# A change to a kernel

A Trainium2 kernel in raw Bass. Each change is traced through the code before it is run; then its result is given, and at the end why.

## The inputs

From the reference program:

~~~python
kernel_name = 'mk_gnn_resnorm_d4_gnn_r32_2c5299'
~~~

The reference program's inputs, by name, type and shape:

~~~text
x: float32 [3125, 128]
src: int32 [50000]
dst: int32 [50000]
edge_attr_32: float32 [50000, 32]
edge_weight1: float32 [50000, 1]
L0_gnn_gamma: float32 [128]
L0_gnn_beta: float32 [128]
L0_gnn_Wl: float32 [128, 256]
L0_gnn_bl: float32 [256]
L0_gnn_Wr: float32 [128, 256]
L0_gnn_br: float32 [256]
L0_gnn_att: float32 [2, 128]
L0_gnn_res_W: float32 [128, 128]
L0_gnn_bias: float32 [128]
L1_gnn_Wl: float32 [128, 128]
L1_gnn_bl: float32 [128]
L1_gnn_Wr: float32 [128, 128]
L1_gnn_br: float32 [128]
L1_gnn_We: float32 [1, 128]
L1_gnn_att: float32 [128]
L1_gnn_bias_out: float32 [128]
L1_gnn_bn_gamma: float32 [128]
L1_gnn_bn_beta: float32 [128]
L2_gnn_W_lin: float32 [3, 32, 128]
L2_gnn_b_lin: float32 [3, 128]
L2_gnn_W1: float32 [3, 128, 128]
L2_gnn_b1: float32 [3, 128]
L2_gnn_W2: float32 [3, 128, 128]
L2_gnn_b2: float32 [3, 128]
L2_gnn_gamma: float32 [3, 128]
L2_gnn_beta: float32 [3, 128]
L3_gnn_W1: float32 [288, 256]
L3_gnn_b1: float32 [256]
L3_gnn_W2: float32 [256, 256]
L3_gnn_b2: float32 [256]
L3_gnn_W3: float32 [256, 128]
L3_gnn_b3: float32 [128]
L3_gnn_Wn1: float32 [256, 256]
L3_gnn_bn1: float32 [256]
L3_gnn_Wn2: float32 [256, 128]
L3_gnn_bn2: float32 [128]
L3_gnn_gamma: float32 [128]
L3_gnn_beta: float32 [128]
~~~

## The kernel

This version passes the check below. Parts that the changes do not touch are left out, as marked.

~~~python
from contextlib import ExitStack
import numpy as np
import concourse.bass as bass
from concourse import mybir
F32 = mybir.dt.float32
BF16 = mybir.dt.bfloat16
I32 = mybir.dt.int32
ALU = mybir.AluOpType
ACT = mybir.ActivationFunctionType
AX = mybir.AxisListType.X
P = 128
NODES, EDGES, D = 3125, 50000, 128
EDGE_D, HID, HEADS, GINE_LAYERS = 32, 256, 2, 3
NODE_BLOCKS = -(-NODES // P)
CB = 4
CHUNKS = -(-NODE_BLOCKS // CB)
NPAD = NODE_BLOCKS * P
SUBS = 4
GROUP_EDGES = SUBS * P
GROUPS = -(-EDGES // GROUP_EDGES)
ITEMS = GROUPS + NODE_BLOCKS - 1
PAIRS = ITEMS // 2
TILES = GROUPS * SUBS
QUADS = (TILES + NODE_BLOCKS - 1) // SUBS
assert QUADS * SUBS == TILES + NODE_BLOCKS - 1 and QUADS <= P and QUADS % 4 == 0
assert ITEMS % 2 == 0 and ITEMS <= P
# ... lines 27 to 32 stand in the diff
C_WIDTH = C_PART + SUBS
BIASES = [("L0_gnn_gamma", D), ("L0_gnn_beta", D), ("L0_gnn_bl", 2 * D), ("L0_gnn_br", 2 * D),
          ("L0_gnn_bias", D), ("L1_gnn_bl", D), ("L1_gnn_br", D), ("L1_gnn_bias_out", D),
          ("L3_gnn_b1", HID), ("L3_gnn_b2", HID), ("L3_gnn_b3", D), ("L3_gnn_gamma", D),
          ("L3_gnn_beta", D)]
BIAS_AT, at = {}, 0
# ... lines 39 to 54 left out
def build(nc, t):
    with ExitStack() as ctx:
        def sb(name, shape, dt=F32):
            return ctx.enter_context(nc.sbuf_tensor(name, shape, dt))
        def sem(name):
            return ctx.enter_context(nc.semaphore(name))
# ... lines 61 to 63 left out
        table1 = scratch("source_rows_narrow", (NPAD, D))
        rel_rows = scratch("rel_rows", (ITEMS, GROUP_EDGES), BF16)
        weight_rows = scratch("weight_rows", (ITEMS, SPLIT * SPLIT, GROUP_EDGES), BF16)
        group_block = scratch("group_block", (ITEMS, 4), I32)
        quad_rel_rows = scratch("quad_rel_rows", (QUADS, GROUP_EDGES), BF16)
        quad_table = scratch("quad_table", (QUADS, 2 * SUBS), I32)
        consts = sb("consts", [P, C_WIDTH])
        ident = consts[:, C_IDENT:C_IDENT + P]
        iota = consts[:, C_IOTA:C_IOTA + P]
        row = consts[:, C_ROW:C_ROW + 1]
        bias_all = sb("bias_all", [P, BIAS_WIDTH])
        weight_all = sb("weight_all", [P, WEIGHT_WIDTH])
# ... lines 76 to 82 stand in the diff
        col_bn = sb("col_bn", [P, 4])
        edge_w1 = sb("edge_w1", [P, HID])
        we_parts = sb("we_parts", [SPLIT * SPLIT, D], BF16)
        att_b = sb("att_b", [P, 3, P])
        X = sb("X", [P, NODE_BLOCKS, D])
        Y = sb("Y", [P, NODE_BLOCKS, D])
        XT = sb("XT", [P, NPAD])
        TMP = sb("TMP", [P, NODE_BLOCKS, D])
# ... lines 91 to 102 left out
        groups_blocks = sb("groups_blocks", [1, ITEMS, 4], I32)
        group_end = sb("group_end", [1, GROUPS], I32)
        idx_all = sb("idx_all", [P, ITEMS, SUBS], I32)
        rel_all = sb("rel_all", [P, ITEMS, SUBS])
        quad_cols = sb("quad_cols", [QUADS, 2 * SUBS], I32)
        quad_block = sb("quad_block", [QUADS, SUBS])
        quad_shift = sb("quad_shift", [QUADS, SUBS])
# ... lines 110 to 125 stand in the diff
        pm = sb("pm", [P, 2, GROUP_EDGES])
        pt = sb("pt", [P, 2, SUBS, P])
        small = sb("small", [P, 8, 2])
        MI, NEGM, DM = (small[:, k, :] for k in range(3))
        quad_parts = pt[0:1, :, :, :].rearrange("p a j n -> p (a j n)")[:, 0:QUADS * 2 * SUBS].bitcast(I32).rearrange("p (q c) -> p q c", c=2 * SUBS)
        row_mask = sb("row_mask", [P, 1])
# ... lines 132 to 134 left out
        psum = ctx.enter_context(nc.psum_tensor("psum", [P, 8, 512], F32))
        consts_in = sem("consts_in")
        def wait(e, s, value):
            if not (isinstance(value, int) and value <= 0):
                e.wait_ge(s, value)
        def hold(e, *waits):
            waits = [(s, v if isinstance(v, int) else e.snap(e.to_reg(v))) for s, v in waits]
            e.wait_ge(consts_in, 16)
            for s, v in waits:
                wait(e, s, v)
        def place(quad, m, layer):
            return m % 2, layer * PAIRS + 2 * quad + m // 2, m, layer * -(-(ITEMS - m) // 4) + quad
        def in_order(e, body, layer=0):
            for i in range(5):
                body(i, *place(i // 4, i % 4, layer))
            with e.Fori(0, (ITEMS - 6) // 4) as k:
# ... lines 151 to 156 left out
            def step(i, *places):
                front(i, *places[0])
                if len(places) > 2:
                    tail(i - 2, *places[2])
                if len(places) > 1:
                    back(i - 1, *places[1])
                mid(i, *places[0])
# ... lines 164 to 189 left out
        row_prepared, row_var, row_sd, row_counted, row_normed, row_turned, row_copied, row_made, row_staged, row_stored = (sem(f"row_{k}") for k in (
            "prepared", "var", "sd", "counted", "normed", "turned", "copied", "made", "staged", "stored"))
        row_calls, row_steps, row_units, row_unmade = [0], [0], [0], [0]
        def rows_to_tables(rows, normed, xt, width, w_src, b_src, dram, stage, chunk_in=None, chunk_prep=None,
# ... lines 194 to 210 left out
            with nc.Block() as block:
# ... lines 212 to 225 left out
                def _(v):
                    def step(ins):
                        row_steps[0] += 1
                        ins.then_inc(row_prepared, 1)
                        v.wait_ge(row_prepared, row_steps[0])
# ... lines 231 to 248 left out
                    def add_bias(c):
                        a, n = c * CB, BLOCKS_OF[c]
                        if w_src is None:
                            v.wait_ge(row_normed, base + c + 1)
                            v.tensor_tensor(stage[:, a:a + n, :], normed[:, a:a + n, :],
                                            b_src.unsqueeze(1).broadcast_to([P, n, width]), ALU.add).then_inc(row_staged, 1)
                            return
                        for k in range(units_of[c]):
                            u, m = first_unit[c] + k, min(per, n - k * per)
                            v.wait_ge(row_made, u - unmade + 1)
                            v.tensor_tensor(stage[:, a + k * per:a + k * per + m, :],
                                            bank(u)[:, 0:m * width].rearrange("p (b w) -> p b w", w=width),
                                            b_src.unsqueeze(1).broadcast_to([P, m, width]), ALU.add).then_inc(row_staged, 1)
# ... lines 262 to 317 left out
                def _(e):
                    def turn(c):
                        e.wait_ge(row_normed, base + c + 1)
                        wait(e, row_copied, base + c - 1 if c >= 2 else 0)
# ... lines 322 to 350 left out
        xr_made, xr_first, xr_rest, xr_second, xr_third = (sem(f"xr_{k}") for k in ("made", "first", "rest", "second", "third"))
# ... lines 352 to 412 left out
        x_in = [sem(f"x_in{c}") for c in range(CHUNKS)]
        weight_split, weight_stored, rel_stored = sem("weight_split"), sem("weight_stored"), sem("rel_stored")
        weight_parts = [TMP[0:ITEMS, 4 + 2 * k:6 + 2 * k, :].rearrange("p b d -> p (b d)").bitcast(BF16) for k in range(SPLIT)]
        bias_split = [sem("bias0_split"), sem("bias1_split")]
        def split_bias(pool, name, at):
# ... lines 418 to 422 left out
            def step(ins):
                count[0] += 1
                ins.then_inc(s, 1)
                pool.wait_ge(s, count[0])
# ... lines 427 to 429 left out
                if k < SPLIT - 1:
                    step(pool.tensor_tensor(rest, rest, part, ALU.subtract))
            step(pool.tensor_scalar(total, parts[0], pick[:, 0:1], None, ALU.mult))
            for k in range(1, SPLIT):
                step(pool.tensor_scalar(rest, parts[k], pick[:, k:k + 1], None, ALU.mult))
# ... lines 435 to 440 stand in the diff
            dve = sem("setup_dve")
            block_stored = sem("block_stored")
            rows_in = sem("rows_in")
            pe = sem("setup_pe")
            ready = sem("setup_rows")
            last_i = TMP[0:ITEMS, 0, 0:GROUPS].bitcast(I32)
            gb_f = TMP[0:ITEMS, 1, 0:4]
            gb_i = TMP[0:ITEMS, 2, 0:4].bitcast(I32)
            last_f = vs[0:ITEMS, 0, 0:GROUPS]
            ew_i = TMP[0:ITEMS, 12:16, :].rearrange("p b d -> p (b d)")
            dst_i = lk[0:ITEMS, 0, :].bitcast(I32)
            src_i = lk[0:ITEMS, 1, :].bitcast(I32)
# ... lines 453 to 459 left out
            def sp_also(sp):
                sp.dma_start(consts[:, :], t["consts"]).then_inc(consts_in, 16)
                sp.dma_start(last_i, t["dst_last"].broadcast_to([ITEMS, GROUPS])).then_inc(last_in, 16)
                rows = t["x"].rearrange("(b p) d -> p b d", p=P)
                for c in range(CHUNKS):
                    sp.dma_start(X[:, c * CB:c * CB + BLOCKS_OF[c], :], rows[:, c * CB:c * CB + BLOCKS_OF[c], :]).then_inc(x_in[c], 16)
                sp.wait_ge(dve, 10)
                sp.dma_start(group_block, gb_i).then_inc(block_stored, 16)
                sp.wait_ge(block_stored, 16)
                sp.dma_start(groups_blocks[:, :, :], group_block.unsqueeze(0)).then_inc(loads, 16)
            def act_first(a):
                wa = WEIGHT_AT["L1_gnn_Wl"][0]
                a.dma_start(cols[:, :], t["cols"]).then_inc(cols_in, 16)
                a.wait_ge(x_in[3], 16)
                a.dma_start(weight_all[:, 0:wa], t["weights"][:, 0:wa]).then_inc(weights_in, 16)
                a.dma_start(bias_all[:, :], t["biases"]).then_inc(bias_in, 16)
                a.dma_start(we_f, t["we"].broadcast_to([SPLIT * SPLIT, D])).then_inc(loads, 16)
# ... lines 477 to 485 stand in the diff
                for rows, out in ((t["dst"], dst_i), (t["src"], src_i), (t["edge_weight"], ew_i)):
                    pool.indirect_dma_start(
                        out=out, out_offset=None, in_=rows,
                        in_offset=bass.IndirectOffsetOnAxis(ap=gb_i[:, 0:1], axis=0)).then_inc(rows_in, 16)
                pool.wait_ge(rows_in, 48)
                n = [0]
                def step(ins, s=ready, count=n):
                    count[0] += 1
                    ins.then_inc(s, 1)
                    pool.wait_ge(s, count[0])
# ... lines 496 to 501 left out
                pool.wait_ge(loads, 8 * 16)
# ... lines 503 to 510 left out
                for k in range(1, SPLIT):
                    step(pool.tensor_scalar(we_f, we_p[k], pick[:, k:k + 1], None, ALU.mult), weight_split, m)
                    step(pool.tensor_tensor(we_s, we_s, we_f, ALU.add), weight_split, m)
# ... lines 514 to 517 left out
            def dve_first(v, _):
                n = [0]
                def step(ins):
                    n[0] += 1
                    ins.then_inc(dve, 1)
                    v.wait_ge(dve, n[0])
# ... lines 524 to 529 left out
                step(v.scalar_tensor_tensor(last_f, last_f, float(NODE_BLOCKS - 1),
                                            iota[0:ITEMS, 0:GROUPS], ALU.min, ALU.add))
                step(v.tensor_scalar(group_end[:, :], last_f[0:1, :], 1.0, None, ALU.add))
                step(v.tensor_scalar(last_f, last_f, row[0:ITEMS, :], None, ALU.is_lt))
                step(v.tensor_reduce(gb_f[:, 0:1], last_f, AX, ALU.add))
                step(v.tensor_tensor(gb_f[:, 1:2], row[0:ITEMS, :], gb_f[:, 0:1], ALU.subtract))
                v.memset(gb_i[:, 3:4], 0)
# ... lines 537 to 543 stand in the diff
                for k in range(3):
                    v.tensor_copy(att_b[:, k, :], cols[:, k:k + 1].broadcast_to([P, P]))
                v.tensor_copy(groups_blocks[:, 2:ITEMS, 3], groups_blocks[:, 0:ITEMS - 2, 2])
                v.wait_ge(pe, 1)
                v.tensor_copy(idx_all[:, :, :].rearrange("p i j -> p j i"), psum[:, 1, :].rearrange("p (j i) -> p j i", j=SUBS)[:, :, 0:ITEMS])
                v.tensor_copy(rel_all[:, :, :].rearrange("p i j -> p j i"), psum[:, 0, :].rearrange("p (j i) -> p j i", j=SUBS)[:, :, 0:ITEMS])
            def skip(e, c):
                if c >= 2:
                    e.wait_ge(skip_taken, 2 * (c - 1))
                for k in range(BLOCKS_OF[c]):
                    b = c * CB + k
                    last = e.matmul(psum[:, 6 + c % 2, k * D:(k + 1) * D], XT[:, b * P:(b + 1) * P], weight("L0_gnn_res_W"), start=True, stop=True)
                last.then_inc(skipped, 1)
            def take_skip(v, _, c):
# ... lines 558 to 560 left out
                v.scalar_tensor_tensor(y, X[:, a:a + n, :], 2.0, psum[:, 6 + c % 2, 0:n * D].rearrange("p (b d) -> p b d", d=D),
                                       ALU.mult, ALU.add).then_inc(skip_taken, 1)
                v.wait_ge(skip_taken, 2 * c + 1)
                v.tensor_tensor(y, y, bias("L0_gnn_bias").unsqueeze(1).broadcast_to([P, n, D]), ALU.add).then_inc(skip_taken, 1)
# ... lines 565 to 579 left out
        rel_in = [sem(f"rel_in{s}") for s in range(2)]
        gathered = [sem(f"gathered{s}") for s in range(4)]
        gat_sems = [sem(f"gat_{k}") for k in (
            "cleared", "hot_t_done", "negs", "g_ready", "g_copied", "v_ready", "v_added", "leaked", "s_ready", "s_masked", "neg_max_new", "max_step",
            "max_done", "p_ready", "scl_ready", "pt_ready", "pt_copied", "o_ready", "acc_done")]
        def gat_edges(number, heads, dram, att, with_weight, target, sp_head=None, dve_head=None):
# ... lines 586 to 588 left out
            w_in = [sem(f"{name}_w_in{s}") for s in range(2)] if with_weight else []
# ... lines 590 to 596 left out
            O = [psum[:, 6 + h, 0:D] for h in range(heads)]
            def block_of(e, i):
                return e.value_load(groups_blocks[0:1, bass.ds(i, 1), 2], min_val=0, max_val=NODE_BLOCKS - 1)
            with nc.Block() as block:
                @block.sync
                def _(sp):
                    def item(i, s, turn, s4, turn4):
                        hold(sp, (hot_t_done, before + i - 1), (negs, before + i - 1))
                        sp.dma_start(rel[:, s, :], rel_rows[bass.ds(i, 1), :].broadcast_to([P, GROUP_EDGES])).then_inc(rel_in[s], 16)
                        if with_weight:
                            hold(sp, (v_ready, before_h + heads * (i - 1)))
                            sp.dma_start(wrow[:, s, :], weight_rows[bass.ds(i, 1), :]).then_inc(w_in[s], 16)
# ... lines 609 to 619 left out
                def _(pool):
                    for i in range(ITEMS):
                        wait(pool, o_ready, before_h + heads * (i - 3))
                        for j in range(SUBS):
                            pool.indirect_dma_start(
                                out=gath[:, i % 4, j, 0:width], out_offset=None, in_=dram,
                                in_offset=bass.IndirectOffsetOnAxis(ap=idx_all[:, i, j:j + 1], axis=0)).then_inc(gathered[i % 4], 16)
                @block.tensor
                def _(e):
                    def front(i, s, turn, s4, turn4):
                        e.wait_ge(gathered[s4], 16 * SUBS * (turn4 + 1))
                        for h in range(heads):
                            wait(e, pt_copied, before_h + heads * (i - 2) + h + 1)
# ... lines 633 to 657 left out
                    def tail(i, s, turn, s4, turn4):
                        wait(e, acc_done, before + i)
# ... lines 660 to 668 left out
                def _(a):
                    def front(i, s, turn, s4, turn4):
                        for h in range(heads):
                            wait(a, leaked, before_h + heads * (i - 1) + h + 1)
                            a.wait_ge(g_ready, before_h + heads * i + h + 1)
                            a.activation(vs[:, h, :], T[h], ACT.Copy).then_inc(g_copied, 1)
                    def mask(i, s, turn):
                        a.wait_ge(rel_in[s], 16 * (turn + 1))
                        wait(a, s_masked, before_h + heads * (i - 1))
# ... lines 678 to 681 left out
                    def back(i, s, turn, s4, turn4):
                        a.wait_ge(neg_max_new, before + i + 1)
                        wait(a, acc_done, before + i - 1)
# ... lines 685 to 689 left out
                        for h in range(heads):
                            a.wait_ge(pt_ready, before_h + heads * i + h + 1)
                            wait(a, o_ready, before_h + heads * i)
# ... lines 693 to 697 left out
                def _(v):
# ... lines 699 to 705 left out
                    def make_hot_t(i, s, turn):
                        v.wait_ge(rel_in[s], 16 * (turn + 1))
                        wait(v, v_ready, before_h + heads * (i - 1))
                        v.tensor_scalar(hot_t[:, s, :], rel[:, s, :], row, None, ALU.is_equal).then_inc(hot_t_done, 1)
                    def read_blocks(i):
                        if isinstance(i, int) and i < 2:
                            blocks["item"] = block_of(v, i)
                        else:
                            _, (blocks["item"], blocks["tail"]) = nc.values_load_multi_w_load_instructions(
                                groups_blocks[0:1, bass.ds(i, 1), 2:4], engines=(mybir.EngineType.DVE,),
                                min_val=0, max_val=NODE_BLOCKS - 1)
                    def front(i, s, turn, s4, turn4):
                        for h in range(heads):
                            wait(v, s_ready, before_h + heads * (i - 1) + h + 1)
                            v.wait_ge(v_ready, before_h + heads * i + h + 1)
                            v.wait_ge(g_copied, before_h + heads * i + h + 1)
                            v.tensor_tensor(vs[:, h, :], V[h], vs[:, h, :], ALU.add).then_inc(v_added, 1)
# ... lines 723 to 725 left out
                            v.scalar_tensor_tensor(lk[:, h, :], vs[:, h, :], 0.2, vs[:, h, :], ALU.mult, ALU.max).then_inc(leaked, 1)
                        if not (isinstance(i, int) and i == ITEMS - 1):
                            make_hot_t(i + 1, 1 - s, turn + s)
                    def mid(i, s, turn, s4, turn4):
# ... lines 730 to 735 left out
                        old = neg_max[:, bass.ds(b, 1), 0:heads].rearrange("p a h -> p (a h)")
                        new = NEGM[:, 0:heads]
                        v.wait_ge(s_masked, before_h + heads * (i + 1))
                        wait(v, max_done, before + i)
                        v.scalar_tensor_tensor(new, MI[:, 0:heads], -1.0, old, ALU.mult, ALU.min).then_inc(neg_max_new, 1)
                        v.wait_ge(neg_max_new, before + i + 1)
                        wait(v, scl_ready, before + i)
                        v.tensor_tensor(DM[:, 0:heads], new, old, ALU.subtract).then_inc(max_step, 1)
                        hold(v, (max_step, before + i + 1))
                        v.tensor_copy(old, new).then_inc(max_done, 1)
                    def tail(i, s, turn, s4, turn4):
# ... lines 747 to 749 left out
                        wait(v, acc_done, before + i)
                        for h in range(heads):
                            v.wait_ge(o_ready, before_h + heads * i + h + 1)
                            a_h = acc[:, bass.ds(b, 1), h, :].rearrange("p a d -> p (a d)")
                            z_h = zsum[:, bass.ds(b, 1), h:h + 1].rearrange("p a h -> p (a h)")
                            v.scalar_tensor_tensor(a_h, a_h, SCL[s][:, h:h + 1], O[h], ALU.mult, ALU.add)
                            last = v.scalar_tensor_tensor(z_h, z_h, SCL[s][:, h:h + 1], ZI[s][:, h:h + 1], ALU.mult, ALU.add)
                        last.then_inc(acc_done, 1)
                    blocks = {}
                    make_hot_t(0, 0, number * PAIRS)
# ... lines 760 to 768 stand in the diff
        def block_of(e, i):
            return e.value_load(groups_blocks[0:1, bass.ds(i, 1), 2], min_val=0, max_val=NODE_BLOCKS - 1)
        def gine_edges(layer):
# ... lines 772 to 831 stand in the diff
                        e.wait_ge(gi["msg"], n + 1)
                        e.wait_ge(gi["hot_done"], n + 1)
                        e.wait_ge(gi["acc_done"], n)
                        for j in range(SUBS):
                            last = e.matmul(O[s], pm[:, s, j * P:(j + 1) * P], hot[:, s, j, :], start=(j == 0), stop=(j == SUBS - 1))
                        last.then_inc(gi["o_ready"], 1)
                    walk(e, front, back, layer=layer)
                @block.vector
                def _(v):
                    v.memset(acc, 0.0).then_inc(gi["cleared"], 1)
                    v.wait_ge(gi["cleared"], layer + 1)
                    def front(i, s, turn, s4, turn4):
                        n = done + i
                        if not isinstance(i, int) or i >= 2:
                            v.wait_ge(gi["o_ready"], done + i - 1)
                        v.tensor_tensor(hot[:, s, :, :], iota.unsqueeze(1).broadcast_to([P, SUBS, P]),
                                        rel_all[:, bass.ds(i, 1), :].rearrange("p a j -> p (a j)").unsqueeze(2).broadcast_to([P, SUBS, P]),
                                        ALU.is_equal).then_inc(gi["hot_done"], 1)
# ... lines 850 to 862 stand in the diff
                        v.wait_ge(gi["acc_done"], n + 1)
                        v.wait_ge(gi["o_ready"], n + 1)
                        a_b = acc[:, bass.ds(b * P, P)]
                        v.tensor_tensor(a_b, a_b, O[s], ALU.add).then_inc(gi["acc_done"], 1)
                    walk(v, front, back, layer=layer)
                @block.scalar
                def _(a):
                    def load(i, s):
                        g = group_of(a, i)
                        if not isinstance(i, int) or i >= 2:
                            a.wait_ge(gi["e_ready"], done + i - 1)
                        a.dma_start(ea[:, s, :], t["edge_attr"][bass.ds(g, 1), :, :].rearrange("a k e -> (a k) e")).then_inc(gi_ea[s], 16)
                    load(0, 0)
                    def item(i, s, turn, s4, turn4):
                        n = done + i
                        if not (isinstance(i, int) and i == ITEMS - 1):
                            load(i + 1, 1 - s)
                        if not isinstance(i, int) or i >= 2:
                            a.wait_ge(gi["o_ready"], n - 1)
                        a.wait_ge(gi["added"], n + 1)
                        a.activation(pm[:, s, :], vs[:, s, :], ACT.Relu).then_inc(gi["msg"], 1)
                    in_order(a, item, layer)
        def mlp_edges(target):
# ... lines 886 to 889 left out
            cleared, hot_t_done, hot_done, counted, h1_ready, h1_added, turned, h1_done, h2_ready, h2_added, h2_done, o_ready, acc_step = (
                sem(f"mlp_{k}") for k in ("cleared", "hot_t_done", "hot_done", "counted", "h1_ready", "h1_added", "turned", "h1_done", "h2_ready", "h2_added",
                                          "h2_done", "o_ready", "acc_step"))
            count_turned, count_copied, count_summed, count_done = (sem(f"mlp_count_{k}") for k in ("turned", "copied", "summed", "done"))
# ... lines 894 to 896 left out
            O = psum[:, 6:8, :].rearrange("p a n -> p (a n)").rearrange("p (j h n) -> p j h n", j=SUBS, h=2)
            ea_hi, ea_rest, ea_mid, ea_split = (sem(f"mlp_ea_{k}") for k in ("hi", "rest", "mid", "split"))
# ... lines 899 to 907 left out
            def parts_of(engine, q, a):
                _, values = nc.values_load_multi_w_load_instructions(
                    quad_parts[0:1, bass.ds(q, 1), a:a + SUBS].rearrange("o q j -> o (q j)"), engines=(engine,),
                    min_val=0, max_val=TILES - 1 if a == 0 else NODE_BLOCKS - 1)
# ... lines 912 to 923 left out
            with nc.Block() as block:
                @block.sync
                def _(sp):
                    def load(q, r):
                        s = r % 2
                        wait(sp, hot_t_done, q - 1)
                        sp.dma_start(rel[:, s, :], quad_rel_rows[bass.ds(q, 1), :].broadcast_to([P, GROUP_EDGES])).then_inc(rel_in[s], 16)
                        tiles = parts_of(mybir.EngineType.SP, q, 0)
                        wait(sp, ea_hi, q - 1)
                        wait(sp, ea_rest, q - 1)
                        for j in range(SUBS):
                            sp.dma_start(ea_all[:, s, j * P:(j + 1) * P],
                                         t["edge_attr_tiles"][bass.ds(tiles[j], 1), :, :].rearrange("a k e -> (a k) e")).then_inc(ea_in[s], 16)
# ... lines 937 to 942 left out
                def _(pool):
                    for q in range(QUADS):
                        wait(pool, h1_added, q - 3)
                        for j in range(SUBS):
                            pool.indirect_dma_start(
                                out=gath[:, q % 4, j, :], out_offset=None, in_=table,
                                in_offset=bass.IndirectOffsetOnAxis(ap=quad_idx[:, q, j:j + 1], axis=0)).then_inc(gathered[q % 4], 16)
                @block.tensor
                def _(e):
                    def first(q, r):
# ... lines 953 to 956 left out
                        wait(e, h1_added, q)
# ... lines 958 to 964 left out
                    def second(q, r):
                        e.wait_ge(h1_done, q + 1)
                        wait(e, h2_added, q)
# ... lines 968 to 971 left out
                    def turn(q, r):
                        e.wait_ge(h1_added, q + 1)
                        wait(e, h1_done, q)
# ... lines 975 to 978 left out
                    def summed(q, r):
# ... lines 980 to 982 left out
                        wait(e, acc_step, SUBS * q)
# ... lines 984 to 987 left out
                    def step(q, r, k):
                        if is_quad(q + 1):
                            first(q + 1, (r + 1) % 4)
                        if is_quad(q):
                            second(q, r)
                        if is_quad(q + 1):
                            turn(q + 1, (r + 1) % 4)
                        if is_quad(q - 1):
                            summed(q - 1, (r - 1) % 4)
# ... lines 997 to 1009 left out
                def _(a):
                    def high_parts(q, r, turn):
                        s = r % 2
                        a.wait_ge(ea_in[s], ea_before + 16 * SUBS * (turn + 1))
                        wait(a, h1_ready, q - 1)
                        a.activation(ea_parts[:, s, :], ea_all[:, s, :], ACT.Copy).then_inc(ea_hi, 1)
                    def middle_parts(q, r):
                        a.wait_ge(ea_rest, q + 1)
                        a.activation(ea_parts[2 * EDGE_D:, r % 2, :], rest[2 * EDGE_D:, :], ACT.Copy).then_inc(ea_mid, 1)
                    def step(q, r, k):
                        if is_quad(q + 2):
                            high_parts(q + 2, (r + 2) % 4, 2 * k + (r + 2) // 2)
                            middle_parts(q + 2, (r + 2) % 4)
                        if is_quad(q + 1):
                            a.wait_ge(turned, q + 2)
                            wait(a, h2_ready, q + 1)
                            a.activation(h1[:, :, :], T, ACT.Relu).then_inc(h1_done, 1)
                        if is_quad(q):
                            wait(a, o_ready, q - 1)
                            a.wait_ge(h2_added, q + 1)
                            a.activation(h2[r % 2], h2a, ACT.Relu).then_inc(h2_done, 1)
# ... lines 1031 to 1035 left out
                    a.activation(counts_t, psum[0:QUADS, 0, :], ACT.Copy).then_inc(count_copied, 1)
                @block.vector
                def _(v):
# ... lines 1039 to 1041 left out
                    def make_hot_t(q, r, turn):
                        s = r % 2
                        v.wait_ge(rel_in[s], rel_before + 16 * (turn + 1))
                        wait(v, h1_ready, q - 1)
                        wait(v, counted, q - 1)
                        v.tensor_scalar(hot_t[:, s, :], rel[:, s, :], row, None, ALU.is_equal).then_inc(hot_t_done, 1)
                        v.wait_ge(hot_t_done, q + 1)
                        v.tensor_reduce(counts[:, bass.ds(q, 1), :].rearrange("p a j -> p (a j)"), hot_t[:, s, :].rearrange("p (j n) -> p j n", j=SUBS),
                                        AX, ALU.add).then_inc(counted, 1)
                    def added(q, r, turn4):
                        v.wait_ge(gathered[r], gathered_before[r] + 16 * SUBS * (turn4 + 1))
                        v.wait_ge(h1_ready, q + 1)
                        wait(v, turned, q)
                        v.tensor_tensor(h1e, H1, gath[:, r, :, :], ALU.add).then_inc(h1_added, 1)
                    def rest_parts(q, r):
                        s = r % 2
                        v.wait_ge(ea_hi, q + 1)
                        wait(v, ea_split, q)
                        v.tensor_tensor(rest[2 * EDGE_D:, :], ea_all[2 * EDGE_D:, s, :], ea_parts[2 * EDGE_D:, s, :], ALU.subtract).then_inc(ea_rest, 1)
                    def low_parts(q, r):
# ... lines 1062 to 1064 left out
                        v.tensor_tensor(low, rest[3 * EDGE_D:, :], low, ALU.subtract).then_inc(ea_split, 1)
                    def make_hot(q, r):
                        wait(v, o_ready, q - 1)
# ... lines 1068 to 1070 left out
                    def shifted(q):
                        v.wait_ge(h2_ready, q + 1)
                        wait(v, h2_done, q)
                        v.tensor_tensor(h2a, H2, bias("L3_gnn_b2").unsqueeze(1).broadcast_to([P, SUBS, HID]), ALU.add).then_inc(h2_added, 1)
                    def taken(q):
                        blocks = parts_of(mybir.EngineType.DVE, q, SUBS)
                        v.wait_ge(o_ready, q + 1)
                        for j in range(SUBS):
                            a_b = acc[:, bass.ds(blocks[j], 1), :, :].rearrange("p a h n -> p (a h) n")
                            wait(v, acc_step, SUBS * q + j)
                            v.tensor_tensor(a_b, a_b, O[:, j, :, :], ALU.add).then_inc(acc_step, 1)
                    def step(q, r, k):
                        if is_quad(q - 2):
                            taken(q - 2)
                        if is_quad(q + 1):
                            added(q + 1, (r + 1) % 4, k + (r + 1) // 4)
                        if is_quad(q + 2):
                            make_hot_t(q + 2, (r + 2) % 4, 2 * k + (r + 2) // 2)
                            rest_parts(q + 2, (r + 2) % 4)
                        if is_quad(q):
                            make_hot(q, r)
                        if is_quad(q + 2):
                            low_parts(q + 2, (r + 2) % 4)
                        if is_quad(q):
                            shifted(q)
# ... lines 1096 to 1100 left out
                    v.tensor_copy(stat[:, 0, :], psum[:, 2, 0:NODE_BLOCKS]).then_inc(count_done, 1)
        edge_w = [wrow_all[:, k, 0:HID] for k in range(2)]
        def quad_places():
            last_in, counted = sem("quad_last_in"), sem("quad_counted")
# ... lines 1105 to 1115 left out
                def step(ins):
                    n[0] += 1
                    ins.then_inc(counted, 1)
                    v.wait_ge(counted, n[0])
# ... lines 1120 to 1134 left out
        def quad_lists():
            rows_in, ready, turned, taken = sem("quad_rows_in"), sem("quad_ready"), sem("quad_turned"), sem("quad_taken")
            stored, rel_stored, parts_in = sem("quad_stored"), sem("quad_rel_stored"), sem("quad_parts_in")
# ... lines 1138 to 1142 left out
            edge_w_split = sem("edge_w_split")
# ... lines 1144 to 1150 left out
            def pool_also(pool):
                for rows, out in ((t["dst_tiles"], dst_i), (t["src_tiles"], src_i)):
                    for j in range(SUBS):
                        pool.indirect_dma_start(
                            out=out[:, j * P:(j + 1) * P], out_offset=None, in_=rows,
                            in_offset=bass.IndirectOffsetOnAxis(ap=quad_cols[:, j:j + 1], axis=0)).then_inc(rows_in, 16)
# ... lines 1157 to 1170 left out
                def step(ins):
                    n[0] += 1
                    ins.then_inc(edge_w_split, 1)
                    pool.wait_ge(edge_w_split, n[0])
# ... lines 1175 to 1180 left out
                for k, (to, at, part) in enumerate(((0, 0, w_hi), (0, 1, w_mid), (0, 2, w_hi), (0, 3, w_hi), (1, 0, w_lo), (1, 2, w_mid))):
                    rows = slice(EDGE_D * at, EDGE_D * (at + 1))
                    pool.tensor_copy(edge_w[to][rows, :], part[rows, :]).then_inc(edge_w_split, 1)
# ... lines 1184 to 1192 left out
            def dve_last(v, _):
                v.wait_ge(turned, 1)
                for k, to in enumerate((quad_rel, quad_idx)):
                    v.tensor_copy(to[:, :, :].rearrange("p q j -> p j q"),
                                  psum[:, k, :].rearrange("p (j q) -> p j q", j=SUBS)[:, :, 0:QUADS]).then_inc(taken, 1)
# ... lines 1198 to 1226 left out
        bn_step, bn_var, bn_sd, bn_scaled = (sem(f"bn_{k}") for k in ("step", "var", "sd", "scaled"))
        bn_calls, bn_steps = [0], [0]
        def bn_dve(v, gamma, beta):
            def step(ins):
                bn_steps[0] += 1
                ins.then_inc(bn_step, 1)
                v.wait_ge(bn_step, bn_steps[0])
# ... lines 1234 to 1242 left out
        def third_rows():
            summed, turned, gelu_done, stat_step, back_ready, shifted, back_taken = (sem(f"gat1_{k}") for k in (
                "summed", "turned", "gelu_done", "stat_step", "back_ready", "shifted", "back_taken"))
            acc = ACC[:, 0:NPAD].rearrange("p (b d) -> p b d", d=D)
            with nc.Block() as block:
                @block.vector
                def _(v):
                    v.tensor_scalar(zsum[:, :, :], zsum[:, :, :], 1e-16, None, ALU.add).then_inc(stat_step, 1)
# ... lines 1251 to 1263 left out
                    v.memset(small[:, 7, :], 0.0).then_inc(gi["acc_done"], 1)
# ... lines 1265 to 1299 left out
        gn_h, gn_mm1, gn_u, gn_mm2, gn_y, gn_stat, gn_normed, gn_turned, gn_rows, gn_stored = (sem(f"gine_node_{k}") for k in (
            "h", "mm1", "u", "mm2", "y", "stat", "normed", "turned", "rows", "stored"))
        def gine_nodes(layer):
# ... lines 1303 to 1308 left out
            with nc.Block() as block:
                @block.vector
                def _(v):
                    for c in range(CHUNKS):
                        v.tensor_tensor(h[:, at(c)], h[:, at(c)], XT[:, at(c)], ALU.add).then_inc(gn_h, 1)
# ... lines 1314 to 1317 left out
                    v.wait_ge(gn_stat, layer + 1)
                    bn_dve(v, gamma, beta)
                    for c in range(CHUNKS):
                        v.wait_ge(gn_turned, base + c + 1)
                        rows = bank_of(4 + c % 4, c).rearrange("p (b d) -> p b d", d=D)
                        a, n = c * CB, BLOCKS_OF[c]
                        if more:
                            v.tensor_tensor(TMP[:, a:a + n, :], rows, gine_blin[:, layer + 1, :].unsqueeze(1).broadcast_to([P, n, D]),
                                            ALU.add).then_inc(gn_rows, 1)
                        else:
                            v.tensor_tensor(Y[:, a:a + n, :], rows, X[:, a:a + n, :], ALU.add).then_inc(gn_rows, 1)
# ... lines 1329 to 1371 left out
                if more:
                    @block.sync
                    def _(sp):
                        rows = table1.rearrange("(b p) d -> p b d", p=P)
                        for c in range(CHUNKS):
                            a, n = c * CB, BLOCKS_OF[c]
                            sp.wait_ge(gn_rows, base + c + 1)
                            sp.dma_start(rows[:, a:a + n, :], TMP[:, a:a + n, :]).then_inc(gn_stored, 16)
                        sp.wait_ge(gn_stored, 16 * (base + CHUNKS))
            bn_calls[0] += 1
        for layer in range(GINE_LAYERS):
# ... lines 1383 to 1387 left out
        def node_out():
            nd_diag, nd_sum, nd_aggr, nd_m1, nd_hid, nd_m2, nd_new, nd_back, nd_rows, nd_step, nd_var, nd_sd, nd_counted, nd_normed, out_done = (
                sem(f"node_{k}") for k in ("diag", "sum", "aggr", "m1", "hid", "m2", "new", "back", "rows", "step", "var", "sd",
# ... lines 1391 to 1407 left out
            with nc.Block() as block:
                @block.vector
                def _(v):
                    n = [0]
                    def step(ins):
                        n[0] += 1
                        ins.then_inc(nd_step, 1)
                        v.wait_ge(nd_step, n[0])
# ... lines 1416 to 1435 left out
                    def added(c):
                        a, m = c * CB, BLOCKS_OF[c]
                        v.wait_ge(nd_back, c + 1)
                        v.tensor_tensor(Y[:, a:a + m, :], bank_of(5 + c % 2, c).rearrange("p (b d) -> p b d", d=D),
                                        X[:, a:a + m, :], ALU.add).then_inc(nd_rows, 1)
# ... lines 1441 to 1536 left out
                def _(sp):
                    rows = t["out"][0:full * P, :].rearrange("(b p) d -> p b d", p=P)
                    for c in range(CHUNKS - 1):
                        sp.wait_ge(nd_normed, count(1, c))
                        a = c * CB
                        sp.dma_start(rows[:, a:a + CB, :], Y[:, a:a + CB, :]).then_inc(out_done, 16)
# ... lines 1543 to 1546 left out
def kernel(**inputs):
# ... lines 1548 to 1551 left out
    def padded(x, fill):
        return np.concatenate([x, np.full((pad,) + x.shape[1:], fill, x.dtype)])
    def spread(v):
        return np.broadcast_to(v.reshape(1, -1), (P, v.size))
    consts = np.zeros((P, C_WIDTH), np.float32)
    consts[:, C_IDENT:C_IDENT + P] = np.eye(P)
    consts[:, C_IOTA:C_IOTA + P] = np.arange(P)
    consts[:, C_ROW] = np.arange(P)
    consts[:, C_PICK:C_PART] = np.arange(P)[:, None] % SPLIT == np.arange(SPLIT)
    consts[:, C_PART:] = np.arange(P)[:, None] * SUBS + np.arange(SUBS)
# ... lines 1562 to 1566 left out
    dst = padded(a["dst"].astype(np.int32), NPAD).reshape(GROUPS, GROUP_EDGES)
    src = padded(a["src"].astype(np.int32), 0).reshape(GROUPS, GROUP_EDGES)
    bn1 = a["L3_gnn_bn1"]
    arrays = {
        "consts": consts,
        "x": np.concatenate([a["x"], np.zeros((NPAD - NODES, D), np.float32)]),
        "dst": dst,
        "dst_last": np.ascontiguousarray(dst[:, -1]).reshape(1, GROUPS),
        "tile_numbers": np.arange(TILES, dtype=np.float32).reshape(1, TILES),
        "dst_tiles": dst.reshape(TILES, P),
# ... lines 1577 to 1586 stand in the diff
                          a["L1_gnn_bn_beta"], bn1[0:D], bn1[D:], a["L3_gnn_bn2"],
                          a["L0_gnn_gamma"], a["L0_gnn_beta"], a["L1_gnn_bias_out"]], axis=1),
# ... lines 1589 to 1595 stand in the diff
    arrays = {k: np.ascontiguousarray(v) for k, v in arrays.items()}
    nc = bacc.Bacc("TRN2", target_bir_lowering=False, num_devices=1)
    t = {k: nc.dram_tensor(f"in_{k}", v.shape, mybir.dt.from_np(v.dtype), kind="ExternalInput").ap()
         for k, v in arrays.items()}
    t["out"] = nc.dram_tensor("out", (NODES, D), F32, kind="ExternalOutput").ap()
    build(nc, t)
    r = run_bass_kernel_spmd(nc, [{f"in_{k}": v for k, v in arrays.items()}], core_ids=[0])
    return r.results[0]["out"]
~~~

## The check

Each version is built for the chip and then run in the instruction-level simulator with its race detector on. The run must end, and the outputs must be finite and agree with the reference within bounds. A version can fail by a data race, a semaphore race, a deadlock, NaN or inf, wrong values, a read of memory that it has not written, or a refusal by the build. The simulator fills memory that was never written with NaN and refuses most reads of bytes that still belong to an earlier tile.

## Change 1, to the kernel above

~~~diff
--- before.py
+++ after.py
@@ -27,6 +27,7 @@
 MASK = 2.0 ** 100
 FLOOR = -1e20
 SPLIT = 3
+RING = 8
 C_IDENT, C_IOTA, C_ROW = 0, P, 2 * P
 C_PICK = 2 * P + 1
 C_PART = C_PICK + SPLIT
@@ -76,7 +77,8 @@
         cols = sb("cols", [P, len(COLS)])
         gine_cols = sb("gine_cols", [P, GINE_LAYERS, GINE_COLS])
         gine_w = sb("gine_w", [P, GINE_LAYERS, 2, D])
-        gine_lin = sb("gine_lin", [EDGE_D, GINE_LAYERS, D])
+        gine_lin = sb("gine_lin", [P, GINE_LAYERS, D])
+        gine_idx = sb("gine_idx", [P, GROUPS, SUBS], I32)
         gine_blin = sb("gine_blin", [P, GINE_LAYERS, D])
         col_stats = sb("col_stats", [P, CHUNKS, 6])
         col_mv = sb("col_mv", [P, 2])
@@ -110,16 +112,16 @@
         quad_sel = sb("quad_sel", [QUADS, SUBS, NODE_BLOCKS])
         quad_idx = idx_all[:, 0:QUADS, :]
         quad_rel = sb("quad_rel", [P, QUADS, SUBS])
-        idx = sb("idx", [P, 4, SUBS], I32)
         rel = sb("rel", [P, 2, GROUP_EDGES], BF16)
         wrow_all = sb("wrow", [P, 2, GROUP_EDGES], BF16)
         wrow = wrow_all[0:SPLIT * SPLIT, :, :]
         gath = sb("gath", [P, 4, SUBS, 2 * D])
+        ring = gath[:, :, :, :].rearrange("p a j d -> p (a j d)").rearrange("p (r j d) -> p r j d", r=RING, j=SUBS)
         hot_t = sb("hot_t", [P, 2, GROUP_EDGES], BF16)
         hot = sb("hot", [P, 2, SUBS, P])
         neg = sb("neg", [P, 2, GROUP_EDGES], BF16)
         ea_all = sb("ea", [P, 2, GROUP_EDGES])
-        ea = ea_all[0:EDGE_D, :, :]
+        ea = ea_all[:, :, 0:P]
         vs = sb("vs", [P, 2, GROUP_EDGES])
         lk = sb("lk", [P, 2, GROUP_EDGES])
         sm = sb("sm", [P, 2, GROUP_EDGES])
@@ -435,6 +437,7 @@
                 step(pool.tensor_tensor(total, total, rest, ALU.add))
             step(pool.tensor_copy(bias_row(name), total))
         skipped, skip_taken = sem("skipped"), sem("skip_taken")
+        gine_idx_in = sem("gine_idx_in")
         def setup_and_first_rows():
             loads = sem("setup_loads")
             last_in, cols_in, weights_in, bias_in = sem("last_in"), sem("cols_in"), sem("weights_in"), sem("bias_in")
@@ -477,9 +480,10 @@
                 a.dma_start(weight_all[:, wa:], t["weights"][:, wa:]).then_inc(loads, 16)
                 a.dma_start(edge_w1[:, :], t["edge_w1"]).then_inc(loads, 16)
                 a.dma_start(gine_w[:, :, :, :], t["gine_w"]).then_inc(loads, 16)
-                a.dma_start(gine_lin[:, :, :], t["gine_lin"].rearrange("l k d -> k l d")).then_inc(loads, 16)
+                a.dma_start(gine_lin[:, :, :], t["gine_lin"]).then_inc(loads, 16)
                 a.dma_start(gine_blin[:, :, :], t["gine_blin"].unsqueeze(0).broadcast_to([P, GINE_LAYERS, D])).then_inc(loads, 16)
                 a.dma_start(gine_cols[:, :, :], t["gine_cols"]).then_inc(loads, 16)
+                a.dma_start(gine_idx[:, :, :], t["src_by_lane"]).then_inc(gine_idx_in, 16)
             def pool_also(pool):
                 pool.memset(ones_rows[:, :], 1.0)
                 pool.wait_ge(dve, 10)
@@ -537,7 +541,7 @@
                 v.tensor_copy(gb_i[:, 2:3], gb_f[:, 1:2])
                 step(v.tensor_copy(gb_i[:, 0:1], gb_f[:, 0:1]))
                 step(v.tensor_scalar(gb_f[:, 2:3], gb_f[:, 1:2], float(P), None, ALU.mult))
-                step(v.tensor_scalar(gb_i[:, 1:2], gb_i[:, 0:1], 3, None, ALU.bitwise_and))
+                step(v.tensor_scalar(gb_i[:, 1:2], gb_i[:, 0:1], RING - 1, None, ALU.bitwise_and))
             def dve_last(v, _):
                 v.wait_ge(loads, 8 * 16)
                 v.wait_ge(cols_in, 16)
@@ -760,9 +764,8 @@
                     walk(v, front, mid=mid, tail=tail, layer=number)
         gi = {k: sem(f"gine_{k}") for k in (
             "hot_done", "e_ready", "added", "msg", "o_ready", "acc_done", "cleared")}
-        gi_idx = [sem(f"gine_idx_in{s}") for s in range(4)]
         gi_ea = [sem(f"gine_ea_in{s}") for s in range(2)]
-        gi_gath = [sem(f"gine_gathered{s}") for s in range(4)]
+        gi_gath = [sem(f"gine_gathered{s}") for s in range(RING)]
         gi_landed, gi_free = sem("gine_landed"), sem("gine_free")
         def group_of(e, i):
             return e.value_load(groups_blocks[0:1, bass.ds(i, 1), 0], min_val=0, max_val=GROUPS - 1)
@@ -772,60 +775,52 @@
             acc = ACC[:, 0:NPAD]
             done = layer * ITEMS
             turns = layer * PAIRS
-            E = [psum[:, s, :] for s in range(2)]
-            O = [psum[:, 2 + s, 0:P] for s in range(2)]
+            E = psum[:, 0:SUBS, 0:D]
+            O = [psum[:, 4 + s, 0:P] for s in range(2)]
             with nc.Block() as block:
-                def turn_of(slot, round):
-                    return layer * -(-(GROUPS - slot) // 4) + round
+                def landings(slot, round):
+                    return 16 * SUBS * (layer * -(-(GROUPS - slot) // RING) + round + 1)
                 def by_group(e, body):
-                    for g in range(4):
+                    for g in range(RING):
                         body(g, g, 0)
-                    with e.Fori(0, (GROUPS - 4) // 4) as k:
-                        for q in range(4):
-                            body(4 * k + 4 + q, q, k + 1)
-                    for g in range(GROUPS - GROUPS % 4, GROUPS):
-                        body(g, g % 4, g // 4)
+                    with e.Fori(0, (GROUPS - RING) // RING) as k:
+                        for q in range(RING):
+                            body(RING * k + RING + q, q, k + 1)
+                    for g in range(GROUPS - GROUPS % RING, GROUPS):
+                        body(g, g % RING, g // RING)
                 @block.sync
                 def _(sp):
-                    def load(g, slot, round):
-                        sp.wait_ge(gi_gath[slot], 16 * SUBS * turn_of(slot, round))
-                        sp.dma_start(idx[:, slot, :], t["src_by_group"][bass.ds(g, 1), :, :].rearrange("a p j -> (a p) j")).then_inc(gi_idx[slot], 16)
+                    def used(g):
+                        end = sp.value_load(group_end[0:1, bass.ds(g, 1)], min_val=1, max_val=ITEMS)
+                        sp.wait_ge(gi["added"], done + end)
+                        sp.nop().then_inc(gi_free, 1)
                     def group(g, slot, round):
-                        if isinstance(g, int) and g == 0:
-                            load(g, slot, round)
-                        if not (isinstance(g, int) and g == GROUPS - 1):
-                            load(g + 1, (slot + 1) % 4, round + (1 if slot == 3 else 0))
+                        hold(sp, (gi_gath[slot], landings(slot, round)))
+                        sp.nop().then_inc(gi_landed, 1)
                         if not isinstance(g, int) or g >= 4:
-                            end = sp.value_load(group_end[0:1, bass.ds(g - 4, 1)], min_val=1, max_val=ITEMS)
-                            sp.wait_ge(gi["added"], done + end)
-                            sp.nop().then_inc(gi_free, 1)
+                            used(g - 4)
                     by_group(sp, group)
+                    for g in range(GROUPS - 4, GROUPS):
+                        used(g)
                 @block.gpsimd
                 def _(pool):
-                    def landed(slot, round):
-                        pool.wait_ge(gi_gath[slot], 16 * SUBS * (turn_of(slot, round) + 1))
-                        pool.nop().then_inc(gi_landed, 1)
-                    def group(g, slot, round):
-                        if not isinstance(g, int) or g >= 4:
-                            hold(pool, (gi_free, layer * (GROUPS - 4) + g - 3))
-                        hold(pool, (gi_idx[slot], 16 * (turn_of(slot, round) + 1)))
+                    pool.wait_ge(gine_idx_in, 16)
+                    for g in range(GROUPS):
+                        if g >= RING:
+                            pool.wait_ge(gi_free, layer * GROUPS + g - RING + 1)
                         for j in range(SUBS):
                             pool.indirect_dma_start(
-                                out=gath[:, slot, j, 0:D], out_offset=None, in_=table1,
-                                in_offset=bass.IndirectOffsetOnAxis(ap=idx[:, slot, j:j + 1], axis=0)).then_inc(gi_gath[slot], 16)
-                        if not (isinstance(g, int) and g == 0):
-                            landed((slot - 1) % 4, round - (1 if slot == 0 else 0))
-                        if isinstance(g, int) and g == GROUPS - 1:
-                            landed(slot, round)
-                    by_group(pool, group)
+                                out=ring[:, g % RING, j, :], out_offset=None, in_=table1,
+                                in_offset=bass.IndirectOffsetOnAxis(ap=gine_idx[:, g, j:j + 1], axis=0)).then_inc(gi_gath[g % RING], 16)
                 @block.tensor
                 def _(e):
                     def front(i, s, turn, s4, turn4):
                         n = done + i
                         e.wait_ge(gi_ea[s], 16 * (turn + 1))
+                        wait(e, gi["added"], n)
                         for j in range(SUBS):
-                            last = e.matmul(E[s][:, j * D:(j + 1) * D], ea[:, s, j * P:(j + 1) * P], gine_lin[:, layer, :],
-                                            start=True, stop=True)
+                            rows = slice(EDGE_D * j, EDGE_D * (j + 1))
+                            last = e.matmul(E[:, j, :], ea[rows, s, :], gine_lin[rows, layer, :], start=True, stop=True)
                         last.then_inc(gi["e_ready"], 1)
                     def back(i, s, turn, s4, turn4):
                         n = done + i
@@ -850,13 +845,13 @@
                         _, (g, slot) = nc.values_load_multi_w_load_instructions(
                             groups_blocks[0:1, bass.ds(i, 1), 0:2], engines=(mybir.EngineType.DVE,),
                             min_val=0, max_val=GROUPS - 1)
-                        slot = nc.s_assert_within(slot, 0, 3)
+                        slot = nc.s_assert_within(slot, 0, RING - 1)
                         v.wait_ge(gi_landed, layer * GROUPS + g + 1)
                         if not isinstance(i, int) or i >= 2:
                             v.wait_ge(gi["msg"], done + i - 1)
                         v.wait_ge(gi["e_ready"], n + 1)
-                        v.tensor_tensor(vs[:, s, :].rearrange("p (j d) -> p j d", j=SUBS), E[s].rearrange("p (j d) -> p j d", j=SUBS),
-                                        gath[:, bass.ds(slot, 1), :, 0:D].rearrange("p a j d -> p (a j) d"), ALU.add).then_inc(gi["added"], 1)
+                        v.tensor_tensor(vs[:, s, :].rearrange("p (j d) -> p j d", j=SUBS), E,
+                                        ring[:, bass.ds(slot, 1), :, :].rearrange("p a j d -> p (a j) d"), ALU.add).then_inc(gi["added"], 1)
                     def back(i, s, turn, s4, turn4):
                         n = done + i
                         b = block_of(v, i)
@@ -1577,10 +1572,10 @@
         "tile_last": np.ascontiguousarray(dst.reshape(TILES, P)[:, -1]).reshape(1, TILES),
         "src": src,
         "src_tiles": src.reshape(TILES, P),
-        "src_by_group": src.reshape(GROUPS, SUBS, P).transpose(0, 2, 1),
+        "src_by_lane": src.reshape(GROUPS, SUBS, P).transpose(2, 0, 1),
         "edge_weight": padded(a["edge_weight1"][:, 0], 0).reshape(GROUPS, GROUP_EDGES),
         "edge_attr_tiles": np.tile(padded(a["edge_attr_32"], 0).reshape(TILES, P, EDGE_D).transpose(0, 2, 1), (1, P // EDGE_D, 1)),
-        "edge_attr": np.ascontiguousarray(padded(a["edge_attr_32"], 0).reshape(GROUPS, GROUP_EDGES, EDGE_D).transpose(0, 2, 1)),
+        "edge_attr": padded(a["edge_attr_32"], 0).reshape(GROUPS, SUBS, P, EDGE_D).transpose(0, 1, 3, 2).reshape(GROUPS, SUBS * EDGE_D, P),
         "biases": np.concatenate([spread(a[n]) for n, _ in BIASES], axis=1),
         "weights": np.concatenate([a[n] for n, _ in WEIGHTS], axis=1),
         "cols": np.stack([a["L0_gnn_att"][0], a["L0_gnn_att"][1], a["L1_gnn_att"], a["L1_gnn_bn_gamma"],
@@ -1589,7 +1584,7 @@
         "edge_w1": np.tile(w1[2 * D:], (P // EDGE_D, 1)),
         "we": a["L1_gnn_We"],
         "gine_w": np.stack([a["L2_gnn_W1"], a["L2_gnn_W2"]]).transpose(2, 1, 0, 3),
-        "gine_lin": a["L2_gnn_W_lin"],
+        "gine_lin": np.tile(a["L2_gnn_W_lin"].transpose(1, 0, 2), (SUBS, 1, 1)),
         "gine_blin": a["L2_gnn_b_lin"],
         "gine_cols": np.stack([a["L2_gnn_b1"], a["L2_gnn_b2"], a["L2_gnn_gamma"], a["L2_gnn_beta"]]).transpose(2, 1, 0),
     }
~~~

### Trace

**Step 1. The hunks in order.**
- Constants: `RING = 8`.
- SBUF: `gine_lin` grows from 32 to 128 partitions, `gine_idx` [128, 98, 4] int32 is new, and `idx` goes. `ring` is a view of `gath`. `ea` becomes all partitions, columns 0:128 of each slot.
- Setup: new semaphore `gine_idx_in`, a changed `gine_lin` load, and a new `gine_idx` load on the Activation queue.
- Column 1 of `gb_i`: mask 3 becomes 7.
- Semaphores: `gi_idx` goes and `gi_gath` has 8 entries.
- `gine_edges`: E moves to banks 0-3, O to banks 4-5. SP now signals landings and frees, Pool is unrolled, and the PE uses four 32-row matmuls behind a new wait on `added`.
- DVE: slot bound 7, and reads E and `ring`.
- Host: `src_by_lane`, `edge_attr` and `gine_lin` are re-laid.

**Step 2. Sizes.** GROUPS = ceil(50000/512) = 98, NODE_BLOCKS = 25, ITEMS = 122. `gath` has 4·4·256 = 4096 elements per partition and `ring` has 8·4·128 = 4096, so the view covers it exactly. SBUF grows by 1568 − 64 = 1504 bytes per partition; `gine_lin` already reserved its bytes on all partitions. The full total cannot be formed from the printed lines. The semaphore count changes by −4 + 4 + 1 = +1.

**Step 3. Host layouts.** `src.reshape(98, 4, 128).transpose(2, 0, 1)` gives [lane, group, sub], so `gine_idx[:, g, j:j+1]` holds in lane p the source of edge g·512 + j·128 + p. `edge_attr` goes (98,4,128,32) → (98,4,32,128) → (98,128,128): row 32j+k is attribute k of sub j, and the column is the lane. `np.tile(W_lin.transpose(1,0,2), (4,1,1))` gives (128, 3, 128), with row 32j+k equal to row k. The rows used by `ea[rows, s, :]` and `gine_lin[rows, layer, :]` therefore match, K = 32, M = 128, N = 128.

**Step 4. Who writes the new bytes before the first read?** `gine_idx` is written by the DMA with `gine_idx_in` +16, and Pool begins each layer with `pool.wait_ge(gine_idx_in, 16)`. That semaphore has one incrementer. `gine_lin` stays on `loads`, whose eight increments are `groups_blocks`, `we_f`, the second weights piece, `edge_w1`, `gine_w`, `gine_lin`, `gine_blin` and `gine_cols`; the new DMA does not join them, so `8 * 16` still means all.

**Step 5. Are the row-tiled matmuls legal?** Operands start at partitions 0, 32, 64 and 96 on both sides. The Trainium skill's TensorE page allows row tiles at those starts and measures four of them running together. The danger is the PSUM page's warning: different row tiles must not write one bank at once. Here `E[:, j, :]` is `psum[:, j, 0:128]`, a separate bank for each j, so that hazard is absent. Each matmul has `start=True` in its own bank, so no bits of another open group are cleared. The one increment sits on the last matmul; matmuls complete in program order, so `e_ready` covers all four.

**Step 6. E is single-buffered now: is the overwrite ordered?** Front of item i waits `added >= done + i`, so DVE has finished reading E of item i−1. At i = 0, layer 0, `wait` drops the value 0; at layer 1 it asks 122, already reached. DVE reads after `e_ready >= n + 1`.

Does the new wait make a cycle? PE front(5) needs DVE front(4), which needs `o_ready >= 3` (items 0 to 2), `msg >= 3` and `e_ready >= 5`. By the shown step order, PE back(2) runs in the step of item 3, before front(5); back(2) needs `msg` 3, which needs `added` 3. Every need named here points to an item before item 5. DVE front(5) then needs PE front(5), with DVE back(3) already passed, whose `o_ready >= 4` comes from PE back(3) in step 4. No cycle.

**Step 7. O.** Banks 4 and 5 are disjoint from E's 0-3. The matmul wait `acc_done >= n`, with the extra increment from `third_rows`' memset, is unchanged and covers item n−2, the last user of O[s].

**Step 8. `by_group` with 8.** Straight groups are 0-7. The loop has (98−8)//8 = 11 trips: trip 0 gives groups 8-15, round 1; trip 10 gives 88-95, round 11. The rest starts at 98 − 2 = 96: slots 0 and 1, round 12. Nothing is missed. In `landings`, the rounds per layer are ceil((98−slot)/8): 13 for slots 0 and 1, 12 for the rest, which match. Layer 1, slot 2, round 0 waits 64·13 = 832, and layer 0 gave 768.

**Step 9. Can a landing wait be met early by another round's increments?** Four DMAs share `gi_gath[slot]`, and the DMA page warns of shared semaphores in flight. The wait asks the full 64 of the round, so all four have landed if the next round's have not begun. Pool issues g ≥ 8 only after `gi_free >= layer*98 + g − 7`, which counts group g−8. `used(g−8)` comes in SP's group g−4, after SP passed the landing wait of g−8. So rounds cannot overlap on a slot. At a layer's start Pool issues 0-7 without a wait; SP has ended the prior layer with `used(94..97)`, the last waiting `added` = done + 122, and the layers are separate Blocks.

**Step 10. Free counts.** Per layer SP does `used(0..93)` in groups 4-97 and `used(94..97)` after, 98 in all, which agrees with `layer * GROUPS`. For g = 97 Pool waits 90 frees, and `used(89)` is the 90th, in SP's group 93, whose landing needs only Pool's group 93. `used(g−4)` needs DVE through group g−4, whose landing was signalled four groups earlier. Items before `end` belong to groups no later than the one named: `group_end` is last_f+1, and an item's group counts the last_f below it. So there is no deadlock. `end` of group 97 is 24+97+1 = 122.

**Step 11. Landing to DVE.** `v.wait_ge(gi_landed, layer * GROUPS + g + 1)`: one engine increments in order, each `nop` follows a wait by the same sequencer on DMA completion, so what it signals is already true. The PSUM page's `nop` warning concerns work in flight on the signalling engine itself; SP has none here. The ring slot is g & 7, equal to Pool's `g % RING`.

**Step 12. `ea` slots.** `load(i)` waits `e_ready >= done + i − 1`, thus item i−2 was consumed; 128×128 fits the view. The removed `idx` and `gi_idx` lose their waits together with their buffer. Whether omitted lines still name them is not visible.

**Step 13. Weighing.** No certain or possible fault is found. The riskiest new access is Pool's overwrite of a ring slot, closed by `pool.wait_ge(gi_free, layer * GROUPS + g - RING + 1)` with SP's `used`; the next is the single E, closed by `wait(e, gi["added"], n)`. The residual doubt is a builder rule on the start at partition 96, and unseen space. The forecast is a pass.

Verdict before the run: it passes the check (chance of passing: 85 in 100).

### Result

The version passed the check. It also gave the right result on a Trainium2 chip.

## Why change 1 passed

A near version failed with a data race:

~~~text
PsumBankConflict: PSUM bank conflict (core 0): DVE READ(psum) and the earlier PE WRITE(psum) both use PSUM bank 0, partitions 0-31, and nothing orders them: the earlier instruction is PE instruction #6299 and engine DVE is only synchronized with PE instructions through #6298.
Prior Instruction I-10877 :  PE Matmult wait:S[gine_ea_in1]>=16 out=[dt.float32@psum_set+128:[[4096, 128], [1, 128]]] in=[dt.float32@gine_lin_set:[[384, 32], [1, 128]], dt.float32@ea_set+512:[[1024, 32], [1, 128]]] start_tensor_calc=True stop_tensor_calc=True tile_size=(32, 128) tile_position=(0, 0) 
[cut]
~~~

From that version to this one:

~~~diff
--- before.py
+++ after.py
@@ -776,5 +776,5 @@
             done = layer * ITEMS
             turns = layer * PAIRS
-            E = [psum[:, 0:SUBS, s * D:(s + 1) * D] for s in range(2)]
+            E = psum[:, 0:SUBS, 0:D]
             O = [psum[:, 4 + s, 0:P] for s in range(2)]
             with nc.Block() as block:
@@ -818,7 +818,8 @@
                         n = done + i
                         e.wait_ge(gi_ea[s], 16 * (turn + 1))
+                        wait(e, gi["added"], n)
                         for j in range(SUBS):
                             rows = slice(EDGE_D * j, EDGE_D * (j + 1))
-                            last = e.matmul(E[s][:, j, :], ea[rows, s, :], gine_lin[rows, layer, :], start=True, stop=True)
+                            last = e.matmul(E[:, j, :], ea[rows, s, :], gine_lin[rows, layer, :], start=True, stop=True)
                         last.then_inc(gi["e_ready"], 1)
                     def back(i, s, turn, s4, turn4):
@@ -850,5 +851,5 @@
                             v.wait_ge(gi["msg"], done + i - 1)
                         v.wait_ge(gi["e_ready"], n + 1)
-                        v.tensor_tensor(vs[:, s, :].rearrange("p (j d) -> p j d", j=SUBS), E[s],
+                        v.tensor_tensor(vs[:, s, :].rearrange("p (j d) -> p j d", j=SUBS), E,
                                         ring[:, bass.ds(slot, 1), :, :].rearrange("p a j d -> p (a j) d"), ALU.add).then_inc(gi["added"], 1)
                     def back(i, s, turn, s4, turn4):
~~~

The easiest place to break was E, which the PE writes and DVE reads in PSUM banks 0 to 3 for every item. In `front`, `wait(e, gi["added"], n)` holds item n's matmuls until DVE's add for item n−1 has completed. `v.wait_ge(gi["e_ready"], n + 1)` orders the other direction.

The near version lacked the first wait and relied on column halves: `psum[:, 0:SUBS, s * D:(s + 1) * D]`. Both halves lie in the same four banks. Its message names a PE Matmult with output at `psum_set+128`, waiting `gine_ea_in1`, tile position (0, 0): the j = 0 matmul of an odd item into E[1], in bank 0. The DVE READ of bank 0 is likely the add of the item before, which reads E[0]. DVE is synchronized only through PE #6298, and the Matmult is #6299, so nothing orders the two.

The deciding rule is in both the message and the Trainium skill's PSUM page: two engines must not access one bank and quadrant at once, disjoint columns included. With the wait, one E buffer is enough. The page measures such collisions as errors on trn2; the near version on a chip is not run.

Between the four row tiles, `E[:, j, :]` gives each its own bank.

The trace in hindsight. The forecast was right. Step 6 decided it: it names `added >= done + i` as what keeps the PE off E until DVE has read item i−1, and walks items 2 to 5 to show no cycle. It frames the risk as overwriting; the near run shows that sharing a bank is already enough, and the same wait covers both. Step 5 closes the row-tile risk.

Recounted: 1504 bytes, 98 frees, 832 against 768, and 122 for the last `end` all hold.

Step 6 assumes that `walk`, whose definition is left out, runs the printed `step`. Step 9 leans on separate Blocks being ordered. The pass settles, for the simulator, the doubts over unseen space, names in omitted lines and the start at partition 96; the correct chip run agrees.

To carry over. When a double-buffered PSUM operand is re-laid so that its halves share banks or become one buffer, check that the PE's next write waits for the reader's completion, since disjoint columns of one bank and quadrant still collide.
